# Four-layer GNN stack in raw Bass: per-bank hand-over of the pairwise-layer PSUM tiles among ScalarE, VectorE and TensorE

A Trainium2 kernel in raw Bass, reviewed for correctness before it was run.

## The reference

~~~python
import numpy as np
import jax
import jax.numpy as jnp
def _softmax(x, axis=-1):
    return jax.nn.softmax(x, axis=axis)
def _gelu(x):
    return jax.nn.gelu(x, approximate=True)
def _silu(x):
    return jax.nn.silu(x)
def _sigmoid(x):
    return jax.nn.sigmoid(x)
def _layernorm(x, axis=-1, eps=1e-05):
    m = jnp.mean(x, axis=axis, keepdims=True)
    v = jnp.var(x, axis=axis, keepdims=True)
    return (x - m) / jnp.sqrt(v + eps)
def _scatter_add(tgt, idx, src, axis=0):
    return tgt.at[idx].add(src)
def _segment_sum(src, seg, n):
    return jax.ops.segment_sum(src, seg, n)
kernel_name = 'mk_adj_preln_d4_adj_r2_ebcba3'
def setup_inputs(seed: int=0):
    np.random.seed(seed)
    _w = jnp.asarray
    def _rec_inputs():
        import jax
        import jax.numpy as jnp
        _gk = jax.random.key(seed)
        x = -0.0002928 + 1 * jax.random.normal(jax.random.fold_in(_gk, 1), (64, 128, 128), jnp.float32)
        _w = (1.0 + jnp.arange(128, dtype=jnp.float32)) ** (-0.5)
        _w = _w / _w.mean()
        _pij = jnp.clip(0.125 * _w[:, None] * _w[None, :], 0.0, 1.0)
        _a = jax.random.uniform(jax.random.fold_in(_gk, 2), (64, 128, 128)) < _pij
        _a = jnp.logical_or(_a, jnp.swapaxes(_a, -1, -2))
        _a = jnp.logical_or(_a, jnp.eye(128, dtype=bool))
        _af = _a.astype(jnp.float32)
        _af = _af * jax.random.uniform(jax.random.fold_in(_gk, 3), (64, 128, 128), jnp.float32, 0.05, 1)
        adj = _af
        _nm = jnp.ones((64, 128), dtype=bool)
        nodemask = _nm
        return (x, adj, nodemask)
    x, adj, nodemask = _rec_inputs()
    def _L0_gnn_setup():
        import jax, jax.numpy as jnp
        import numpy as np
        NFEAT, NHID = (128, 128)
        key = jax.random.key(seed)
        k1, k2, k3, k4 = jax.random.split(key, 4)
        x = jax.random.normal(k1, (32, 512, NFEAT), dtype=jnp.float32)
        adj = jax.random.uniform(k2, (32, 512, 512), dtype=jnp.float32)
        bound = 1.0 / np.sqrt(NHID)
        W = jax.random.uniform(k3, (NFEAT, NHID), dtype=jnp.float32, minval=-bound, maxval=bound)
        b = jax.random.uniform(k4, (NHID,), dtype=jnp.float32, minval=-bound, maxval=bound)
        return {'x': x, 'adj': adj, 'W': W, 'b': b}
    _L0_gnn_all = _L0_gnn_setup()
    _L0_gnn_in = {k: v for k, v in _L0_gnn_all.items() if k in ('W', 'b')}
    del _L0_gnn_all
    def _L1_gnn_setup():
        import jax, jax.numpy as jnp
        import numpy as np
        B, S, H, HID = (1, 512, 128, 128)
        LN_EPS = 1e-05
        def _layernorm(y, gamma, beta):
            mu = jnp.mean(y, axis=-1, keepdims=True)
            var = jnp.mean(jnp.square(y - mu), axis=-1, keepdims=True)
            return (y - mu) * jax.lax.rsqrt(var + LN_EPS) * gamma + beta
        key = jax.random.key(seed)
        ks = jax.random.split(key, 8)
        x = jax.random.normal(ks[0], (B, S, H), dtype=jnp.float32)
        adj = jax.random.uniform(ks[1], (B, S, S), dtype=jnp.float32)
        W1 = jax.random.normal(ks[2], (2 * H, HID), dtype=jnp.float32) / np.sqrt(2 * H)
        b1 = jnp.zeros((HID,), dtype=jnp.float32)
        W2 = jax.random.normal(ks[3], (HID, HID), dtype=jnp.float32) / np.sqrt(HID)
        b2 = jnp.zeros((HID,), dtype=jnp.float32)
        gamma = jnp.ones((HID,), dtype=jnp.float32)
        beta = jnp.zeros((HID,), dtype=jnp.float32)
        return {'x': x, 'adj': adj, 'W1': W1, 'b1': b1, 'W2': W2, 'b2': b2, 'gamma': gamma, 'beta': beta}
    _L1_gnn_all = _L1_gnn_setup()
    _L1_gnn_in = {k: v for k, v in _L1_gnn_all.items() if k in ('W1', 'b1', 'W2', 'b2', 'gamma', 'beta')}
    del _L1_gnn_all
    def _L2_gnn_setup():
        import jax, jax.numpy as jnp
        import numpy as np
        BS, N, D_IN, D_OUT = (8, 1024, 128, 128)
        key = jax.random.key(seed)
        k1, k2, k3, k4 = jax.random.split(key, 4)
        x = jax.random.normal(k1, (BS, N, D_IN), dtype=jnp.float32)
        adj = jax.random.uniform(k2, (BS, N, N), dtype=jnp.float32)
        theta = jax.random.normal(k3, (D_IN, D_OUT), dtype=jnp.float32) * (1.0 / np.sqrt(D_OUT))
        bias = jax.random.normal(k4, (D_OUT,), dtype=jnp.float32) * (1.0 / np.sqrt(D_OUT))
        return {'x': x, 'adj': adj, 'theta': theta, 'bias': bias}
    _L2_gnn_all = _L2_gnn_setup()
    _L2_gnn_in = {k: v for k, v in _L2_gnn_all.items() if k in ('theta', 'bias')}
    del _L2_gnn_all
    def _L3_gnn_setup():
        import jax, jax.numpy as jnp
        import numpy as np
        B, N, F, H = (16, 512, 128, 128)
        key = jax.random.key(seed)
        k1, k2, k3, k4, k5 = jax.random.split(key, 5)
        x = jax.random.normal(k1, (B, N, F), dtype=jnp.float32)
        adjacency = (jax.random.uniform(k2, (B, N, N)) < 0.05).astype(jnp.float32)
        node_mask = jax.random.uniform(k3, (B, N)) < 0.9
        W1 = jax.random.normal(k4, (F, H), dtype=jnp.float32) / np.sqrt(F)
        b1 = jnp.zeros((H,), dtype=jnp.float32)
        W2 = jax.random.normal(k5, (H, F), dtype=jnp.float32) / np.sqrt(H)
        b2 = jnp.zeros((F,), dtype=jnp.float32)
        eps = jnp.zeros((1,), dtype=jnp.float32)
        return {'x': x, 'adjacency': adjacency, 'node_mask': node_mask, 'W1': W1, 'b1': b1, 'W2': W2, 'b2': b2, 'eps': eps}
    _L3_gnn_all = _L3_gnn_setup()
    _L3_gnn_in = {k: v for k, v in _L3_gnn_all.items() if k in ('W1', 'b1', 'W2', 'b2', 'eps')}
    del _L3_gnn_all
    return {'x': x, 'adj': adj, 'nodemask': nodemask, 'L0_gnn_W': _L0_gnn_in['W'], 'L0_gnn_b': _L0_gnn_in['b'], 'L1_gnn_W1': _L1_gnn_in['W1'], 'L1_gnn_b1': _L1_gnn_in['b1'], 'L1_gnn_W2': _L1_gnn_in['W2'], 'L1_gnn_b2': _L1_gnn_in['b2'], 'L1_gnn_gamma': _L1_gnn_in['gamma'], 'L1_gnn_beta': _L1_gnn_in['beta'], 'L2_gnn_theta': _L2_gnn_in['theta'], 'L2_gnn_bias': _L2_gnn_in['bias'], 'L3_gnn_W1': _L3_gnn_in['W1'], 'L3_gnn_b1': _L3_gnn_in['b1'], 'L3_gnn_W2': _L3_gnn_in['W2'], 'L3_gnn_b2': _L3_gnn_in['b2'], 'L3_gnn_eps': _L3_gnn_in['eps']}
def reference(x, adj, nodemask, L0_gnn_W, L0_gnn_b, L1_gnn_W1, L1_gnn_b1, L1_gnn_W2, L1_gnn_b2, L1_gnn_gamma, L1_gnn_beta, L2_gnn_theta, L2_gnn_bias, L3_gnn_W1, L3_gnn_b1, L3_gnn_W2, L3_gnn_b2, L3_gnn_eps):
    import jax
    import jax.numpy as jnp
    def _L0_gnn_ref(x, adj, W, b):
        import jax, jax.numpy as jnp
        import numpy as np
        NFEAT, NHID = (128, 128)
        support = jnp.einsum('bnf,fh->bnh', x, W)
        out = jnp.einsum('bnm,bmh->bnh', adj, support) + b
        return jax.nn.relu(out)
    def _L1_gnn_ref(x, adj, W1, b1, W2, b2, gamma, beta):
        import jax, jax.numpy as jnp
        import numpy as np
        B, S, H, HID = (1, 512, 128, 128)
        LN_EPS = 1e-05
        def _layernorm(y, gamma, beta):
            mu = jnp.mean(y, axis=-1, keepdims=True)
            var = jnp.mean(jnp.square(y - mu), axis=-1, keepdims=True)
            return (y - mu) * jax.lax.rsqrt(var + LN_EPS) * gamma + beta
        hi = jnp.einsum('bsh,hk->bsk', x, W1[:H])
        hj = jnp.einsum('bsh,hk->bsk', x, W1[H:])
        h = jax.nn.relu(hi[:, :, None, :] + hj[:, None, :, :] + b1)
        y = jnp.einsum('bijk,kl->bijl', h, W2) + b2
        y = _layernorm(y, gamma, beta)
        out = jnp.einsum('bij,bijh->bih', adj, y)
        return out
    def _L2_gnn_ref(x, adj, theta, bias):
        import jax, jax.numpy as jnp
        import numpy as np
        BS, N, D_IN, D_OUT = (8, 1024, 128, 128)
        n = adj.shape[1]
        adj = adj + jnp.eye(n, dtype=adj.dtype)
        deg = jnp.sum(adj, axis=2)
        d_inv_sqrt = 1.0 / jnp.sqrt(deg)
        adj_norm = adj * d_inv_sqrt[:, :, None] * d_inv_sqrt[:, None, :]
        support = jnp.einsum('bni,io->bno', x, theta)
        out = jnp.einsum('bnm,bmo->bno', adj_norm, support) + bias
        return out
    def _L3_gnn_ref(x, adjacency, node_mask, W1, b1, W2, b2, eps):
        import jax, jax.numpy as jnp
        import numpy as np
        B, N, F, H = (16, 512, 128, 128)
        x_agg = jnp.einsum('bnf,bnm->bmf', x, adjacency)
        h = (1.0 + eps) * x + x_agg
        y = jnp.maximum(h @ W1 + b1, 0.0) @ W2 + b2
        return jnp.where(node_mask[..., None], y, jnp.zeros((), dtype=y.dtype))
    h = jnp.maximum(_layernorm(x, axis=-1), 0.0)
    x = x + _L0_gnn_ref(h, adj, L0_gnn_W, L0_gnn_b)
    h = jnp.maximum(_layernorm(x, axis=-1), 0.0)
    x = x + _L1_gnn_ref(h, adj, L1_gnn_W1, L1_gnn_b1, L1_gnn_W2, L1_gnn_b2, L1_gnn_gamma, L1_gnn_beta)
    h = jnp.maximum(_layernorm(x, axis=-1), 0.0)
    x = x + _L2_gnn_ref(h, adj, L2_gnn_theta, L2_gnn_bias)
    h = jnp.maximum(_layernorm(x, axis=-1), 0.0)
    x = x + _L3_gnn_ref(h, adj, nodemask, L3_gnn_W1, L3_gnn_b1, L3_gnn_W2, L3_gnn_b2, L3_gnn_eps)
    return x
_drawn_inputs = setup_inputs
def setup_inputs(seed=0):
    import zlib
    import numpy as np
    out = dict(_drawn_inputs(seed))
    spreads = {'L1_gnn_b1': (0.0, 0.1),
     'L1_gnn_b2': (0.0, 0.1),
     'L1_gnn_gamma': (1.0, 0.2),
     'L1_gnn_beta': (0.0, 0.1),
     'L3_gnn_b1': (0.0, 2.0),
     'L3_gnn_b2': (0.0, 0.8)}
    factors = {'L0_gnn_b': 4.085, 'L2_gnn_bias': 8.0}
    for name, (base, spread) in spreads.items():
        noise = np.random.default_rng([zlib.crc32(name.encode()), seed]).standard_normal(out[name].shape)
        drawn = base * np.exp(spread * noise) if base else spread * noise
        out[name] = jnp.asarray(drawn.astype(out[name].dtype))
    for name, factor in factors.items():
        out[name] = (out[name] * factor).astype(out[name].dtype)
    return out
~~~

## The kernel before

This version failed with a data race:

~~~text
PsumBankConflict: PSUM bank conflict (core 0): DVE READ(PS) and the earlier Activation READ(PS) both use PSUM bank 0, partitions 0-31, and nothing orders them: the earlier instruction is Activation instruction #277 and engine DVE is only synchronized with Activation instructions through #273. Two engines may not access one 2048-byte PSUM bank within the same 32-partition quadrant at the same time, reads included and whether or not their bytes overlap (here partitions 0-127 on Activation and 0-127 on DVE): the bank is one single-ported RAM per partition and the hardware does not arbitrate. On trn2 the NEFF runs to completion and NRT reports TRAINIUM_NC_ERROR_TYPE_PSUM_COLLISION (NRT_EXEC_COMPLETED_WITH_ERR, code 1004), a colliding read can return corrupted data and a colliding Activation or DVE write is mostly dropped; measured for every pairing of a PE write, an Activation read or write and a DVE read or write in one block, clean across quadrants and across banks. Order the two with a semaphore wait, or put them on different banks. (neuron-cc's scheduler fences such pairs, in a pass concourse does not run; Tile serializes the accesses to each PSUM bank.)
Prior Instruction I-612 : ACT Activation out=[dt.bfloat16@AF0_set+384:[[1024, 128], [1, 128]], dt.float32@VAR_set+7:[[64, 128], [1, 1]]] in=[dt.float32@PS_set+384:[[4096, 128], [1, 128]], 0, 0.08838834764831845, 0] func=ActivationFunctionType.Square  update:S[act_used]++1
[cut]
~~~

~~~python
from contextlib import ExitStack
import concourse.bass as bass
from concourse import mybir
F32 = mybir.dt.float32
BF16 = mybir.dt.bfloat16
F16 = mybir.dt.float16
U8 = mybir.dt.uint8
ALU = mybir.AluOpType
ACT = mybir.ActivationFunctionType
AX = mybir.AxisListType
P = 128
GRAPHS = 64
EPS = 1e-5
NB = 4
CW = NB * P
SLOTS = 2
ROUNDS = GRAPHS // (NB * SLOTS)
CHUNKS = GRAPHS // NB
UG = 8
GW = UG * P
GROUPS = GRAPHS * P // UG
RING = 4
ITERS = GROUPS // RING
GPG = P // UG
QUAD = 4
QUADS = P // QUAD
PARTS = 3
DVE_UNITS = 1
ACT_UNITS = UG - DVE_UNITS
SZ = 64.0
SW = 64.0
def gnn_stack(nc, x, adj, nodemask, w0, b0, w1, b1, w2, b2, gamma, beta, theta, bias2,
              w31, b31, w32, b32, eps3, out):
    a_scratch = nc.dram_tensor("a_scratch", [GRAPHS, PARTS, P, P], BF16, kind="Internal").ap()
    with ExitStack() as ctx:
        def sb(name, shape, dt=F32):
            return ctx.enter_context(nc.sbuf_tensor(name, shape, dt))
        def sem(name):
            return ctx.enter_context(nc.semaphore(name))
        X = sb("X", [P, GRAPHS * P])
        ADJT = sb("ADJT", [P, GRAPHS * P])
        NAT = sb("NAT", [P, GRAPHS * P])
        BT = sb("BT", [P, GRAPHS * P])
        S = sb("S", [P, GRAPHS])
        DINV = sb("DINV", [P, GRAPHS])
        DSQ = sb("DSQ", [P, GRAPHS])
        MASK = sb("MASK", [P, GRAPHS])
        W0 = sb("W0", [P, P]); W1A = sb("W1A", [P, P]); W1B = sb("W1B", [P, P]); W2 = sb("W2", [P, P])
        W2C = sb("W2C", [P, P])
        NW2C = sb("NW2C", [P, P])
        TH = sb("TH", [P, P]); W31 = sb("W31", [P, P]); W32 = sb("W32", [P, P])
        B0R = sb("B0R", [P, P]); B2R = sb("B2R", [P, P]); BETAR = sb("BETAR", [P, P])
        BIAS2R = sb("BIAS2R", [P, P]); B32R = sb("B32R", [P, P])
        B2C = sb("B2C", [P, P])
        B1 = sb("B1", [P, 1]); NB1 = sb("NB1", [P, 1]); B31 = sb("B31", [P, 1])
        GAM = sb("GAM", [P, 1]); E3 = sb("E3", [P, 1]); E3P1 = sb("E3P1", [P, 1]); EPSC = sb("EPSC", [P, 1])
        MEANS = sb("MEANS", [P, 4])
        IDENT = sb("IDENT", [P, P])
        GAMS = sb("GAMS", [P, 1])
        DIAGE = sb("DIAGE", [P, P])
        NHALF = sb("NHALF", [P, UG])
        MRAW = sb("MRAW", [GRAPHS, P], U8); MROW = sb("MROW", [GRAPHS, P])
        SEL = sb("SEL", [P, QUADS, P], BF16)
        def slots(name, shape, dt=F32):
            return [sb(f"{name}{c}", shape, dt) for c in range(SLOTS)]
        ADJ = slots("ADJ", [P, NB, P])
        H = slots("H", [P, NB, P])
        TT = slots("TT", [P, NB, P])
        T1 = slots("T1", [P, NB, P])
        AF = slots("AF", [P, NB, P])
        APART = slots("APART", [P, NB, PARTS, P], BF16)
        ST = slots("ST", [P, NB, 6]); MV = slots("MV", [P, NB, 2])
        SD = slots("SD", [P, NB]); RS = slots("RS", [P, NB]); NM = slots("NM", [P, NB])
        RSD = slots("RSD", [P, NB]); NMD = slots("NMD", [P, NB])
        HID = sb("HID", [P, RING, UG, P])
        AROWS = sb("AROWS", [P, 2, QUAD * P], BF16)
        ZH = sb("ZH", [P, RING, UG, P], F16)
        ZL = sb("ZL", [P, RING, UG, P], F16)
        JUNK = [t[:].rearrange("p b l -> p (b l)").bitcast(BF16).rearrange("p (u l) -> p u l", l=P) for t in AF]
        STZ = sb("STZ", [P, RING, DVE_UNITS, 6])
        VAR = sb("VAR", [P, RING, UG, 2])
        VE = sb("VE", [P, RING, UG]); RSTD = sb("RSTD", [P, RING, UG]); W32F = sb("W32F", [P, RING, UG])
        W16 = sb("W16", [P, RING, UG, 2], F16)
        PS = ctx.enter_context(nc.psum_tensor("PS", [P, 8, 512], F32))
        def bank(c, k):
            return PS[:, 4 * c + k, :].rearrange("p (b l) -> p b l", b=NB)
        def chunk(t, n):
            return t[:, bass.ds(n * CW, CW)].rearrange("p (b l) -> p b l", b=NB)
        def graph_at(base):
            if isinstance(base, int):
                return base * RING // GPG
            return nc.s_assert_within(base >> 2, 0, GRAPHS - 1,
                                      skip_runtime_bounds_check_because="base is below ITERS")
        def rows4(t):
            return t[:, :].rearrange("p (o l) -> p o l", o=1).broadcast_to([P, NB, P])
        def cols4(t, n):
            return t[:, bass.ds(n * NB, NB)].rearrange("p (b o) -> p b o", o=1).broadcast_to([P, NB, P])
        weights_in = sem("weights_in"); passed = sem("passed")
        const_step = sem("const_step"); pool_const = sem("pool_const"); ident_ready = sem("ident_ready")
        setup_step = sem("setup_step"); setup_done = sem("setup_done")
        mask_turned = sem("mask_turned")
        loaded = [sem(f"loaded{c}") for c in range(SLOTS)]
        reloaded = [sem(f"reloaded{c}") for c in range(SLOTS)]
        a_stored = [sem(f"a_stored{c}") for c in range(SLOTS)]
        out_stored = [sem(f"out_stored{c}") for c in range(SLOTS)]
        class Norm:
            def __init__(self, n):
                self.stats, self.var, self.std, self.rstd, self.scale, self.scaled, self.h = (
                    sem(f"ln{n}_{s}") for s in ("stats", "var", "std", "rstd", "scale", "scaled", "h"))
        ln = [Norm(n) for n in range(4)]
        adj_turned = sem("adj_turned"); adjt_kept = sem("adjt_kept"); rowsum = sem("rowsum")
        l0_agg = sem("l0_agg"); l0_agg_copied = sem("l0_agg_copied"); l0_out = sem("l0_out")
        l0_biased = sem("l0_biased"); x1_ready = sem("x1_ready")
        h_turned = sem("h_turned"); h_turned_copied = sem("h_turned_copied")
        ab_ready = sem("ab_ready"); na_kept = sem("na_kept"); b_kept = sem("b_kept")
        a_prod = sem("a_prod"); a_full = sem("a_full"); a_part0 = sem("a_part0")
        a_rest = sem("a_rest"); a_part1 = sem("a_part1"); a_part2 = sem("a_part2")
        rows_in = sem("rows_in"); hid_ready = sem("hid_ready"); z_ready = sem("z_ready")
        zh_ready = sem("zh_ready"); zl_ready = sem("zl_ready")
        act_used = sem("act_used")
        bn_done = sem("bn_done"); var_ready = sem("var_ready")
        weight_step = sem("weight_step"); weight_ready = sem("weight_ready")
        ring_free = sem("ring_free"); u_free = sem("u_free")
        deg_ready = sem("deg_ready"); deg_root = sem("deg_root"); dinv_ready = sem("dinv_ready")
        beta_prod = sem("beta_prod"); beta_added = sem("beta_added"); u_scaled = sem("u_scaled"); u_turned = sem("u_turned")
        x2_ready = sem("x2_ready"); bias_added = sem("bias_added")
        l2_agg = sem("l2_agg"); l2_agg_copied = sem("l2_agg_copied"); l2_out = sem("l2_out")
        l2_normed = sem("l2_normed"); x3_ready = sem("x3_ready")
        l3_agg = sem("l3_agg"); l3_agg_copied = sem("l3_agg_copied"); l3_mid = sem("l3_mid")
        l3_relu = sem("l3_relu"); l3_out = sem("l3_out"); l3_biased = sem("l3_biased")
        l3_masked = sem("l3_masked"); x4_ready = sem("x4_ready")
        WEIGHT_LOADS = 17
        def wait_apart(eng, semaphore, count):
            eng.wait_ge(semaphore, count)
            eng.sem_inc(passed, 1)
        block = ctx.enter_context(nc.Block())
        @block.sync
        def _(sp):
            def column(v):
                return v.rearrange("(p o) -> p o", o=1)
            def everywhere(v):
                return v.rearrange("(o l) -> o l", o=1).broadcast_to([P, P])
            def load(n, c):
                sp.dma_start(chunk(X, n), x[bass.ds(n * NB, NB)].rearrange("b n f -> n b f")).then_inc(loaded[c], 16)
                sp.dma_start(ADJ[c][:], adj[bass.ds(n * NB, NB)].rearrange("b n f -> n b f")).then_inc(loaded[c], 16)
            def store_a(n, c):
                sp.wait_ge(a_part2, n + 1)
                sp.dma_start(a_scratch[bass.ds(n * NB, NB)].rearrange("b t i l -> i (b t) l"),
                             APART[c][:].rearrange("p b t l -> p (b t) l")).then_inc(a_stored[c], 16)
            for c in range(SLOTS):
                load(c, c)
                sp.sem_inc(a_stored[c], 16)
            for dst, src in ((W0, w0), (W1A, w1[0:P]), (W1B, w1[P:2 * P]), (W2, w2), (TH, theta),
                             (W31, w31), (W32, w32), (B0R, everywhere(b0)), (B2R, everywhere(b2)),
                             (BETAR, everywhere(beta)), (BIAS2R, everywhere(bias2)), (B32R, everywhere(b32)),
                             (B1, column(b1)), (B31, column(b31)), (GAM, column(gamma)),
                             (E3, eps3.rearrange("(o l) -> o l", o=1).broadcast_to([P, 1])), (MRAW, nodemask)):
                sp.dma_start(dst[:], src).then_inc(weights_in, 16)
            with sp.Fori(1, ROUNDS) as r:
                for c in range(SLOTS):
                    sp.wait_ge(adj_turned, r * SLOTS + (c + 1 - SLOTS))
                    sp.wait_ge(rowsum, r * SLOTS + (c + 1 - SLOTS))
                    load(r * SLOTS + c, c)
                for c in range(SLOTS):
                    store_a((r - 1) * SLOTS + c, c)
            for c in range(SLOTS):
                store_a((ROUNDS - 1) * SLOTS + c, c)
            for c in range(SLOTS):
                sp.wait_ge(a_stored[c], 16 * (ROUNDS + 1))
            def load_rows(b, slot):
                sp.dma_start(AROWS[0:PARTS * QUADS, slot, :],
                             a_scratch[b].rearrange("t (q s) l -> (t q) (s l)", s=QUAD)).then_inc(rows_in, 16)
            load_rows(0, 0)
            sp.wait_ge(rows_in, 16)
            load_rows(1, 1)
            with sp.Fori(1, GRAPHS // 2) as t:
                for k in range(2):
                    sp.wait_ge(rows_in, t * 32 + 16 * k)
                    sp.wait_ge(z_ready, t * (4 * GPG) + 2 * GPG * (k - 1))
                    load_rows(t * 2 + k, k)
            def reload(n, c):
                sp.dma_start(ADJ[c][:], adj[bass.ds(n * NB, NB)].rearrange("b n f -> n b f")).then_inc(reloaded[c], 16)
            def store_out(n, c):
                sp.wait_ge(x4_ready, n + 1)
                sp.dma_start(out[bass.ds(n * NB, NB)].rearrange("b n f -> n b f"), chunk(X, n)).then_inc(out_stored[c], 16)
            for c in range(SLOTS):
                reload(c, c)
            with sp.Fori(1, ROUNDS) as r:
                for c in range(SLOTS):
                    sp.wait_ge(l3_agg, r * SLOTS + (c + 1 - SLOTS))
                    reload(r * SLOTS + c, c)
                for c in range(SLOTS):
                    store_out((r - 1) * SLOTS + c, c)
            for c in range(SLOTS):
                store_out((ROUNDS - 1) * SLOTS + c, c)
            for c in range(SLOTS):
                sp.wait_ge(out_stored[c], 16 * ROUNDS)
        @block.gpsimd
        def _(pool):
            nc.gpsimd.memset(IDENT[:], 0.0).then_inc(const_step, 1)
            nc.gpsimd.memset(SEL[:], 0.0).then_inc(const_step, 1)
            nc.gpsimd.memset(AROWS[:], 0.0).then_inc(pool_const, 1)
            nc.gpsimd.memset(NHALF[:], -0.5).then_inc(pool_const, 1)
            nc.gpsimd.memset(EPSC[:], EPS).then_inc(pool_const, 1)
            pool.wait_ge(const_step, 2)
            nc.gpsimd.affine_select(out=IDENT[:], in_=IDENT[:], compare_op=ALU.not_equal, fill=1.0, base=0,
                                    pattern=[[-1, P]], channel_multiplier=1).then_inc(ident_ready, 1)
            for t in range(PARTS):
                pool.wait_ge(const_step, 2 + t)
                nc.gpsimd.affine_select(out=SEL[:], in_=SEL[:], compare_op=ALU.not_equal, fill=1.0, base=-QUADS * t,
                                        pattern=[[-1, QUADS], [0, P]], channel_multiplier=1).then_inc(const_step, 1)
            pool.wait_ge(adjt_kept, CHUNKS)
            pool.wait_ge(pool_const, 3)
            with pool.Fori(0, ITERS) as it:
                for s in range(RING):
                    g1 = it * RING + (s + 1)
                    pool.wait_ge(act_used, it * (2 * RING) + 2 * (s + 1))
                    wait_apart(pool, var_ready, g1)
                    nc.gpsimd.tensor_scalar(VE[:, s], VAR[:, s, :, 1], 1.0 / (SZ * SZ * SW * SW), EPS / (SW * SW),
                                            ALU.mult, ALU.add).then_inc(weight_step, 1)
                    pool.wait_ge(weight_step, it * (3 * RING) + (3 * s + 1))
                    nc.gpsimd.tensor_tensor(RSTD[:, s], VE[:, s], NHALF[:], ALU.pow).then_inc(weight_step, 1)
                    pool.wait_ge(weight_step, it * (3 * RING) + (3 * s + 2))
                    turned = ADJT[:, bass.ds(it * (RING * UG) + s * UG, UG)]
                    nc.gpsimd.tensor_tensor(W32F[:, s], RSTD[:, s], turned, ALU.mult)
                    nc.gpsimd.tensor_tensor(W16[:, s, :, 0], RSTD[:, s], turned, ALU.mult).then_inc(weight_step, 1)
                    pool.wait_ge(weight_step, it * (3 * RING) + (3 * s + 3))
                    nc.gpsimd.tensor_tensor(W16[:, s, :, 1], W32F[:, s], W16[:, s, :, 0],
                                            ALU.subtract).then_inc(weight_ready, 1)
            with pool.Fori(0, ROUNDS) as r:
                for c in range(SLOTS):
                    n = r * SLOTS + c
                    if c == 0:
                        pool.wait_ge(rowsum, CHUNKS)
                    nc.gpsimd.tensor_tensor(T1[c][:], rows4(BETAR), cols4(S, n), ALU.mult).then_inc(beta_prod, 1)
                for c in range(SLOTS):
                    n = r * SLOTS + c
                    pool.wait_ge(beta_prod, n + 1)
                    nc.gpsimd.tensor_tensor(chunk(X, n), chunk(X, n), T1[c][:], ALU.add).then_inc(beta_added, 1)
                for c in range(SLOTS):
                    n = r * SLOTS + c
                    wait_apart(pool, ln[2].h, n + 1)
                    nc.gpsimd.tensor_tensor(chunk(X, n), chunk(X, n), rows4(BIAS2R), ALU.add).then_inc(bias_added, 1)
                pool.wait_ge(x4_ready, r * SLOTS + SLOTS)
        @block.scalar
        def _(act):
            def norm_std(L, c, n):
                act.wait_ge(L.var, n + 1)
                nc.scalar.activation(SD[c][:], MV[c][:, :, 1], ACT.Sqrt, bias=EPSC[:, 0:1]).then_inc(L.std, 1)
            def norm_relu(L, c, n, rs, nm, ready):
                wait_apart(act, ready, n + 1)
                for b in range(NB):
                    ins = nc.scalar.activation(H[c][:, b, :], X[:, bass.ds(n * CW + b * P, P)], ACT.Relu,
                                               bias=nm[c][:, b:b + 1], scale=rs[c][:, b:b + 1])
                ins.then_inc(L.h, 1)
            act.wait_ge(pool_const, 3)
            act.wait_ge(setup_done, 1)
            with act.Fori(0, ROUNDS) as r:
                for c in range(SLOTS):
                    n = r * SLOTS + c
                    act.wait_ge(adj_turned, n + 1)
                    nc.scalar.activation(chunk(ADJT, n), bank(c, 0), ACT.Copy).then_inc(adjt_kept, 1)
                for c in range(SLOTS):
                    norm_std(ln[0], c, r * SLOTS + c)
                for c in range(SLOTS):
                    norm_relu(ln[0], c, r * SLOTS + c, RS, NM, ln[0].scale)
                for c in range(SLOTS):
                    n = r * SLOTS + c
                    act.wait_ge(l0_agg, n + 1)
                    nc.scalar.activation(TT[c][:], bank(c, 1), ACT.Copy).then_inc(l0_agg_copied, 1)
                for c in range(SLOTS):
                    norm_std(ln[1], c, r * SLOTS + c)
                for c in range(SLOTS):
                    norm_relu(ln[1], c, r * SLOTS + c, RS, NM, ln[1].scale)
                for c in range(SLOTS):
                    n = r * SLOTS + c
                    act.wait_ge(h_turned, n + 1)
                    nc.scalar.activation(TT[c][:], bank(c, 3), ACT.Copy).then_inc(h_turned_copied, 1)
                for c in range(SLOTS):
                    n = r * SLOTS + c
                    act.wait_ge(ab_ready, n + 1)
                    nc.scalar.activation(H[c][:], bank(c, 0), ACT.Identity, bias=NB1[:, 0:1], scale=-1.0)
                    nc.scalar.activation(chunk(NAT, n), bank(c, 0), ACT.Identity, bias=NB1[:, 0:1],
                                         scale=-1.0).then_inc(na_kept, 1)
                for c in range(SLOTS):
                    n = r * SLOTS + c
                    act.wait_ge(a_full, n + 1)
                    act.wait_ge(a_stored[c], r * 16 + 16)
                    nc.scalar.activation(APART[c][:, :, 0, :], AF[c][:], ACT.Copy).then_inc(a_part0, 1)
                for c in range(SLOTS):
                    n = r * SLOTS + c
                    act.wait_ge(a_rest, n + 1)
                    nc.scalar.activation(APART[c][:, :, 1, :], T1[c][:], ACT.Copy).then_inc(a_part1, 1)
            with act.Fori(0, ITERS) as it:
                for s in range(RING):
                    zb = 2 * (s % 2)
                    act.wait_ge(z_ready, it * (2 * RING) + 2 * (s + 1))
                    act.wait_ge(ring_free, it * RING + (s + 1))
                    nc.scalar.activation(ZH[:, s].rearrange("p u l -> p (u l)"),
                                         PS[:, zb:zb + 2, :].rearrange("p a l -> p (a l)"), ACT.Copy).then_inc(zh_ready, 1)
                    for u in range(ACT_UNITS):
                        ins = nc.scalar.activation(JUNK[s % 2][:, u, :], PS[:, zb + u // QUAD, (u % QUAD) * P:(u % QUAD + 1) * P],
                                                   ACT.Square, scale=float(P) ** -0.5,
                                                   accum_out=VAR[:, s, u, 1:2])
                        if u in (QUAD - 1, ACT_UNITS - 1):
                            ins.then_inc(act_used, 1)
            act.wait_ge(deg_ready, 1)
            nc.scalar.activation(DSQ[:], DINV[:], ACT.Sqrt).then_inc(deg_root, 1)
            act.wait_ge(u_free, GROUPS // 2 + 2)
            with act.Fori(0, ROUNDS) as r:
                for c in range(SLOTS):
                    n = r * SLOTS + c
                    nc.scalar.activation(AF[c][:], chunk(NAT, n), ACT.Copy, scale=GAMS[:, 0:1]).then_inc(u_scaled, 1)
                for c in range(SLOTS):
                    norm_std(ln[2], c, r * SLOTS + c)
                for c in range(SLOTS):
                    norm_relu(ln[2], c, r * SLOTS + c, RSD, NMD, ln[2].scaled)
                for c in range(SLOTS):
                    n = r * SLOTS + c
                    act.wait_ge(l2_agg, n + 1)
                    nc.scalar.activation(TT[c][:], bank(c, 1), ACT.Copy).then_inc(l2_agg_copied, 1)
                for c in range(SLOTS):
                    norm_std(ln[3], c, r * SLOTS + c)
                for c in range(SLOTS):
                    norm_relu(ln[3], c, r * SLOTS + c, RS, NM, ln[3].scale)
                for c in range(SLOTS):
                    n = r * SLOTS + c
                    act.wait_ge(l3_agg, n + 1)
                    nc.scalar.activation(TT[c][:], bank(c, 3), ACT.Copy).then_inc(l3_agg_copied, 1)
                for c in range(SLOTS):
                    n = r * SLOTS + c
                    act.wait_ge(l3_mid, n + 1)
                    nc.scalar.activation(AF[c][:], bank(c, 0), ACT.Relu, bias=B31[:, 0:1]).then_inc(l3_relu, 1)
        @block.vector
        def _(dve):
            def norm_stats(L, c, n):
                for b in range(NB):
                    ins = nc.vector.bn_stats(ST[c][:, b, :], X[:, bass.ds(n * CW + b * P, P)])
                ins.then_inc(L.stats, 1)
            def norm_var(L, c, n):
                wait_apart(dve, L.stats, n + 1)
                for b in range(NB):
                    ins = nc.vector.bn_aggr(MV[c][:, b, :], ST[c][:, b, :])
                ins.then_inc(L.var, 1)
            def norm_rstd(L, c, n):
                dve.wait_ge(L.std, n + 1)
                nc.vector.reciprocal(RS[c][:], SD[c][:]).then_inc(L.rstd, 1)
            def norm_shift(L, c, n):
                dve.wait_ge(L.rstd, n + 1)
                nc.vector.scalar_tensor_tensor(out=NM[c][:], in0=MV[c][:, :, 0], scalar=-1.0, in1=RS[c][:],
                                               op0=ALU.mult, op1=ALU.mult).then_inc(L.scale, 1)
            dve.wait_ge(weights_in, 16 * WEIGHT_LOADS)
            nc.vector.tensor_reduce(MEANS[:, 0:1], W2[:], AX.X, ALU.add)
            nc.vector.tensor_reduce(MEANS[:, 1:2], B2R[:], AX.X, ALU.add)
            nc.vector.tensor_scalar(NB1[:], B1[:], -1.0, None, ALU.mult)
            nc.vector.tensor_copy(MROW[:], MRAW[:])
            nc.vector.tensor_scalar(E3P1[:], E3[:], 1.0, None, ALU.add).then_inc(setup_step, 1)
            dve.wait_ge(setup_step, 1)
            nc.vector.tensor_scalar(MEANS[:, 2:4], MEANS[:, 0:2], 1.0 / P, None, ALU.mult).then_inc(setup_step, 1)
            dve.wait_ge(setup_step, 2)
            dve.wait_ge(ident_ready, 1)
            nc.vector.tensor_scalar(W2C[:], W2[:], MEANS[:, 2:3], SZ, ALU.subtract, ALU.mult)
            nc.vector.tensor_scalar(NW2C[:], W2[:], MEANS[:, 2:3], -SZ, ALU.subtract, ALU.mult)
            nc.vector.tensor_scalar(B2C[:], B2R[:], MEANS[:, 3:4], SZ, ALU.subtract, ALU.mult)
            nc.vector.tensor_scalar(GAMS[:], GAM[:], 1.0 / (SZ * SW), None, ALU.mult)
            nc.vector.tensor_scalar(DIAGE[:], IDENT[:], E3P1[:, 0:1], None, ALU.mult).then_inc(setup_done, 1)
            with dve.Fori(0, ROUNDS) as r:
                for c in range(SLOTS):
                    dve.wait_ge(loaded[c], r * 32 + 32)
                    norm_stats(ln[0], c, r * SLOTS + c)
                for c in range(SLOTS):
                    norm_var(ln[0], c, r * SLOTS + c)
                for c in range(SLOTS):
                    n = r * SLOTS + c
                    nc.vector.tensor_reduce(S[:, bass.ds(n * NB, NB)], ADJ[c][:], AX.X, ALU.add).then_inc(rowsum, 1)
                for c in range(SLOTS):
                    norm_rstd(ln[0], c, r * SLOTS + c)
                for c in range(SLOTS):
                    norm_shift(ln[0], c, r * SLOTS + c)
                for c in range(SLOTS):
                    n = r * SLOTS + c
                    dve.wait_ge(l0_out, n + 1)
                    nc.vector.tensor_tensor(T1[c][:], bank(c, 2), rows4(B0R), ALU.add).then_inc(l0_biased, 1)
                for c in range(SLOTS):
                    n = r * SLOTS + c
                    dve.wait_ge(l0_biased, n + 1)
                    nc.vector.scalar_tensor_tensor(out=chunk(X, n), in0=T1[c][:], scalar=0.0, in1=chunk(X, n),
                                                   op0=ALU.max, op1=ALU.add).then_inc(x1_ready, 1)
                for c in range(SLOTS):
                    wait_apart(dve, x1_ready, r * SLOTS + (c + 1))
                    norm_stats(ln[1], c, r * SLOTS + c)
                for c in range(SLOTS):
                    norm_var(ln[1], c, r * SLOTS + c)
                for c in range(SLOTS):
                    norm_rstd(ln[1], c, r * SLOTS + c)
                for c in range(SLOTS):
                    norm_shift(ln[1], c, r * SLOTS + c)
                for c in range(SLOTS):
                    n = r * SLOTS + c
                    dve.wait_ge(ab_ready, n + 1)
                    nc.vector.tensor_copy(chunk(BT, n), bank(c, 1)).then_inc(b_kept, 1)
                for c in range(SLOTS):
                    n = r * SLOTS + c
                    dve.wait_ge(a_prod, n + 1)
                    nc.vector.tensor_tensor(AF[c][:], bank(c, 2), rows4(B2C), ALU.add).then_inc(a_full, 1)
                for c in range(SLOTS):
                    n = r * SLOTS + c
                    dve.wait_ge(a_part0, n + 1)
                    nc.vector.tensor_tensor(T1[c][:], AF[c][:], APART[c][:, :, 0, :], ALU.subtract).then_inc(a_rest, 1)
                for c in range(SLOTS):
                    n = r * SLOTS + c
                    dve.wait_ge(a_part1, n + 1)
                    nc.vector.tensor_tensor(APART[c][:, :, 2, :], T1[c][:], APART[c][:, :, 1, :],
                                            ALU.subtract).then_inc(a_part2, 1)
            def hidden(cols, graph, slot):
                a = NAT[:, bass.ds(cols, UG)].rearrange("p (u o) -> p u o", o=1).broadcast_to([P, UG, P])
                b = BT[:, bass.ds(graph * P, P)].rearrange("p (o j) -> p o j", o=1).broadcast_to([P, UG, P])
                nc.vector.tensor_tensor(HID[:, slot], a, b, ALU.max).then_inc(hid_ready, 1)
            def keep_u(it, pair):
                dve.wait_ge(ring_free, it * RING + (2 * pair + 2 + RING))
                nc.vector.tensor_reduce(NAT[:, bass.ds(it * (RING * UG) + pair * 2 * UG, 2 * UG)],
                                        PS[:, 6 + pair, 0:4 * UG].rearrange("p (i t) -> p i t", t=2),
                                        AX.X, ALU.add).then_inc(u_free, 1)
            def group(it, s, ahead, keep):
                if ahead:
                    hidden(it * (RING * UG) + (s + 2) * UG, graph_at(it + (s + 2) // RING), (s + 2) % RING)
                zb = 2 * (s % 2)
                dve.wait_ge(zh_ready, it * RING + (s + 1))
                nc.vector.tensor_tensor(ZL[:, s].rearrange("p u l -> p (u l)"),
                                        PS[:, zb:zb + 2, :].rearrange("p a l -> p (a l)"),
                                        ZH[:, s].rearrange("p u l -> p (u l)"), ALU.subtract).then_inc(zl_ready, 1)
                for u in range(DVE_UNITS):
                    col = (ACT_UNITS + u) % QUAD * P
                    ins = nc.vector.bn_stats(STZ[:, s, u, :], PS[:, zb + 1, col:col + P])
                ins.then_inc(bn_done, 1)
                if keep and s % 2 == 0:
                    keep_u(it - 1, s // 2)
                wait_apart(dve, bn_done, it * RING + (s + 1))
                for u in range(DVE_UNITS):
                    ins = nc.vector.bn_aggr(VAR[:, s, ACT_UNITS + u, :], STZ[:, s, u, :])
                ins.then_inc(var_ready, 1)
            dve.sem_inc(u_free, 2)
            dve.wait_ge(na_kept, CHUNKS)
            dve.wait_ge(b_kept, CHUNKS)
            hidden(0, 0, 0)
            hidden(UG, 0, 1)
            for s in range(RING):
                group(0, s, True, False)
            with dve.Fori(1, ITERS - 1) as it:
                for s in range(RING):
                    group(it, s, True, True)
            for s in range(RING):
                group(ITERS - 1, s, s + 2 < RING, True)
            for pair in range(2):
                keep_u(ITERS - 1, pair)
            dve.wait_ge(rowsum, CHUNKS)
            nc.vector.tensor_scalar(DINV[:], S[:], 1.0, None, ALU.add).then_inc(deg_ready, 1)
            dve.wait_ge(deg_root, 1)
            nc.vector.reciprocal(DINV[:], DSQ[:]).then_inc(dinv_ready, 1)
            dve.wait_ge(mask_turned, 1)
            nc.vector.tensor_copy(MASK[:], PS[:, 7, 0:GRAPHS]).then_inc(setup_step, 1)
            with dve.Fori(0, ROUNDS) as r:
                for c in range(SLOTS):
                    n = r * SLOTS + c
                    dve.wait_ge(u_turned, n + 1)
                    dve.wait_ge(beta_added, n + 1)
                    nc.vector.tensor_tensor(chunk(X, n), chunk(X, n), bank(c, 0), ALU.add).then_inc(x2_ready, 1)
                for c in range(SLOTS):
                    wait_apart(dve, x2_ready, r * SLOTS + (c + 1))
                    norm_stats(ln[2], c, r * SLOTS + c)
                for c in range(SLOTS):
                    norm_var(ln[2], c, r * SLOTS + c)
                for c in range(SLOTS):
                    norm_rstd(ln[2], c, r * SLOTS + c)
                for c in range(SLOTS):
                    norm_shift(ln[2], c, r * SLOTS + c)
                for c in range(SLOTS):
                    n = r * SLOTS + c
                    dve.wait_ge(ln[2].scale, n + 1)
                    dve.wait_ge(dinv_ready, 1)
                    nc.vector.tensor_tensor(RSD[c][:], RS[c][:], DINV[:, bass.ds(n * NB, NB)], ALU.mult)
                    nc.vector.tensor_tensor(NMD[c][:], NM[c][:], DINV[:, bass.ds(n * NB, NB)],
                                            ALU.mult).then_inc(ln[2].scaled, 1)
                for c in range(SLOTS):
                    n = r * SLOTS + c
                    dve.wait_ge(l2_out, n + 1)
                    nc.vector.tensor_tensor(T1[c][:], bank(c, 2), cols4(DINV, n), ALU.mult).then_inc(l2_normed, 1)
                for c in range(SLOTS):
                    n = r * SLOTS + c
                    dve.wait_ge(l2_normed, n + 1)
                    dve.wait_ge(bias_added, n + 1)
                    nc.vector.tensor_tensor(chunk(X, n), T1[c][:], chunk(X, n), ALU.add).then_inc(x3_ready, 1)
                for c in range(SLOTS):
                    wait_apart(dve, x3_ready, r * SLOTS + (c + 1))
                    norm_stats(ln[3], c, r * SLOTS + c)
                for c in range(SLOTS):
                    norm_var(ln[3], c, r * SLOTS + c)
                for c in range(SLOTS):
                    norm_rstd(ln[3], c, r * SLOTS + c)
                for c in range(SLOTS):
                    norm_shift(ln[3], c, r * SLOTS + c)
                for c in range(SLOTS):
                    n = r * SLOTS + c
                    dve.wait_ge(l3_out, n + 1)
                    nc.vector.tensor_tensor(T1[c][:], bank(c, 1), rows4(B32R), ALU.add).then_inc(l3_biased, 1)
                for c in range(SLOTS):
                    n = r * SLOTS + c
                    dve.wait_ge(l3_biased, n + 1)
                    dve.wait_ge(setup_step, 3)
                    nc.vector.tensor_tensor(T1[c][:], T1[c][:], cols4(MASK, n), ALU.mult).then_inc(l3_masked, 1)
                for c in range(SLOTS):
                    n = r * SLOTS + c
                    dve.wait_ge(l3_masked, n + 1)
                    nc.vector.tensor_tensor(chunk(X, n), T1[c][:], chunk(X, n), ALU.add).then_inc(x4_ready, 1)
        @block.tensor
        def _(pe):
            def four(dst, c, lhs, rhs, *more):
                pairs = [(lhs, rhs), *more]
                for b in range(NB):
                    for k, (l, m) in enumerate(pairs):
                        ins = nc.tensor.matmul(dst[:, b, :], l(b), m(b), start=(k == 0), stop=(k == len(pairs) - 1))
                return ins
            def graph_of(t, n):
                return lambda b: t[:, bass.ds(n * CW + b * P, P)]
            pe.wait_ge(ident_ready, 1)
            pe.wait_ge(setup_done, 1)
            with pe.Fori(0, ROUNDS) as r:
                for c in range(SLOTS):
                    n = r * SLOTS + c
                    pe.wait_ge(loaded[c], r * 32 + 32)
                    for b in range(NB):
                        ins = nc.tensor.transpose(bank(c, 0)[:, b, :], ADJ[c][:, b, :], IDENT[:])
                    ins.then_inc(adj_turned, 1)
                for c in range(SLOTS):
                    n = r * SLOTS + c
                    pe.wait_ge(adjt_kept, n + 1)
                    pe.wait_ge(ln[0].h, n + 1)
                    four(bank(c, 1), c, lambda b: H[c][:, b, :], graph_of(ADJT, n)).then_inc(l0_agg, 1)
                for c in range(SLOTS):
                    n = r * SLOTS + c
                    pe.wait_ge(l0_agg_copied, n + 1)
                    four(bank(c, 2), c, lambda b: TT[c][:, b, :], lambda b: W0[:]).then_inc(l0_out, 1)
                for c in range(SLOTS):
                    n = r * SLOTS + c
                    pe.wait_ge(ln[1].h, n + 1)
                    for b in range(NB):
                        ins = nc.tensor.transpose(bank(c, 3)[:, b, :], H[c][:, b, :], IDENT[:])
                    ins.then_inc(h_turned, 1)
                for c in range(SLOTS):
                    n = r * SLOTS + c
                    pe.wait_ge(h_turned_copied, n + 1)
                    ht = TT[c][:].rearrange("p b l -> p (b l)")
                    nc.tensor.matmul(PS[:, 4 * c, :], W1A[:], ht, start=True, stop=True)
                    nc.tensor.matmul(PS[:, 4 * c + 1, :], W1B[:], ht, start=True, stop=True).then_inc(ab_ready, 1)
                for c in range(SLOTS):
                    n = r * SLOTS + c
                    pe.wait_ge(na_kept, n + 1)
                    for b in range(NB):
                        ins = nc.tensor.matmul(bank(c, 2)[:, b, :], H[c][:, b, :], NW2C[:], start=True, stop=True)
                    ins.then_inc(a_prod, 1)
                pe.wait_ge(b_kept, r * SLOTS + SLOTS)
                pe.wait_ge(a_full, r * SLOTS + SLOTS)
            def product(base, k, first=False):
                graph = graph_at(base)
                if k == 0:
                    pe.wait_ge(rows_in, graph * 16 + 16)
                pe.wait_ge(hid_ready, base * RING + (k + 1))
                for q in range(2):
                    if not first:
                        pe.wait_ge(act_used, base * (2 * RING) + (2 * k - 3 + q))
                        pe.wait_ge((zl_ready, bn_done)[q], base * RING + (k - 1))
                    zq = PS[:, 2 * (k % 2) + q, :]
                    nc.tensor.matmul(zq, SEL[:, bass.ds((base & 3) * (2 * RING) + (2 * k + q), 1), :].rearrange("p o j -> p (o j)"),
                                     AROWS[:, bass.ds(graph & 1, 1), :].rearrange("p o l -> p (o l)"),
                                     start=True, stop=False, skip_group_check=True)
                    for u in range(QUAD):
                        ins = nc.tensor.matmul(zq[:, u * P:(u + 1) * P], HID[:, k, QUAD * q + u, :], W2C[:],
                                               start=False, stop=(u == QUAD - 1), skip_group_check=True)
                    ins.then_inc(z_ready, 1)
            def weighted_sum(base, k):
                pe.wait_ge(weight_ready, base * RING + (k + 1))
                pe.wait_ge(zl_ready, base * RING + (k + 1))
                if k % 2 == 0:
                    pe.wait_ge(u_free, base * 2 + (k // 2 + 1))
                for u in range(UG):
                    col = 2 * ((k % 2) * UG + u)
                    nc.tensor.matmul(PS[:, 6 + k // 2, col:col + 2], ZH[:, k, u, :], W16[:, k, u, :],
                                     start=True, stop=False, skip_group_check=True)
                    ins = nc.tensor.matmul(PS[:, 6 + k // 2, col:col + 1], ZL[:, k, u, :], W16[:, k, u, 0:1],
                                           start=False, stop=True, skip_group_check=True)
                ins.then_inc(ring_free, 1)
            pe.wait_ge(pool_const, 3)
            pe.wait_ge(const_step, 2 + PARTS)
            pe.sem_inc(ring_free, RING)
            product(0, 0, first=True)
            product(0, 1, first=True)
            product(0, 2)
            with pe.Fori(0, ITERS - 1) as it:
                for s in range(RING):
                    product(it + (s + 3) // RING, (s + 3) % RING)
                    weighted_sum(it, s)
            product(ITERS - 1, RING - 1)
            for s in range(RING):
                weighted_sum(ITERS - 1, s)
            pe.wait_ge(act_used, 2 * GROUPS)
            pe.wait_ge(bn_done, GROUPS)
            pe.wait_ge(u_free, GROUPS // 2 + 2)
            nc.tensor.transpose(PS[:, 7, 0:GRAPHS], MROW[:], IDENT[0:GRAPHS, 0:GRAPHS]).then_inc(mask_turned, 1)
            pe.wait_ge(setup_step, 3)
            with pe.Fori(0, ROUNDS) as r:
                for c in range(SLOTS):
                    n = r * SLOTS + c
                    pe.wait_ge(u_scaled, n + 1)
                    for b in range(NB):
                        ins = nc.tensor.transpose(bank(c, 0)[:, b, :], AF[c][:, b, :], IDENT[:])
                    ins.then_inc(u_turned, 1)
                for c in range(SLOTS):
                    n = r * SLOTS + c
                    pe.wait_ge(ln[2].h, n + 1)
                    four(bank(c, 1), c, lambda b: H[c][:, b, :], graph_of(ADJT, n),
                         (lambda b: H[c][:, b, :], lambda b: IDENT[:])).then_inc(l2_agg, 1)
                for c in range(SLOTS):
                    n = r * SLOTS + c
                    pe.wait_ge(l2_agg_copied, n + 1)
                    four(bank(c, 2), c, lambda b: TT[c][:, b, :], lambda b: TH[:]).then_inc(l2_out, 1)
                for c in range(SLOTS):
                    n = r * SLOTS + c
                    pe.wait_ge(ln[3].h, n + 1)
                    pe.wait_ge(reloaded[c], r * 16 + 16)
                    four(bank(c, 3), c, lambda b: H[c][:, b, :], lambda b: ADJ[c][:, b, :],
                         (lambda b: H[c][:, b, :], lambda b: DIAGE[:])).then_inc(l3_agg, 1)
                for c in range(SLOTS):
                    n = r * SLOTS + c
                    pe.wait_ge(l3_agg_copied, n + 1)
                    nc.tensor.matmul(PS[:, 4 * c, :], W31[:], TT[c][:].rearrange("p b l -> p (b l)"),
                                     start=True, stop=True).then_inc(l3_mid, 1)
                for c in range(SLOTS):
                    n = r * SLOTS + c
                    pe.wait_ge(l3_relu, n + 1)
                    four(bank(c, 1), c, lambda b: AF[c][:, b, :], lambda b: W32[:]).then_inc(l3_out, 1)
                pe.wait_ge(l3_biased, r * SLOTS + SLOTS)
_ARGS = ["x", "adj", "nodemask", "L0_gnn_W", "L0_gnn_b", "L1_gnn_W1", "L1_gnn_b1", "L1_gnn_W2", "L1_gnn_b2",
         "L1_gnn_gamma", "L1_gnn_beta", "L2_gnn_theta", "L2_gnn_bias", "L3_gnn_W1", "L3_gnn_b1", "L3_gnn_W2",
         "L3_gnn_b2", "L3_gnn_eps"]
def kernel(**inputs):
    import numpy as _np
    import concourse.bacc as _bacc
    from concourse import mybir as _mybir
    from concourse.bass_utils import run_bass_kernel_spmd as _run
    nc = _bacc.Bacc("TRN2", target_bir_lowering=False, num_devices=1)
    arrays, args = {}, []
    for name in _ARGS:
        a = _np.ascontiguousarray(inputs[name])
        if a.dtype == _np.bool_:
            a = a.view(_np.uint8)
        arrays[f"in_{name}"] = a
        args.append(nc.dram_tensor(f"in_{name}", a.shape, _mybir.dt.from_np(a.dtype), kind="ExternalInput").ap())
    out = nc.dram_tensor("out_x", (GRAPHS, P, P), F32, kind="ExternalOutput").ap()
    gnn_stack(nc, *args, out)
    r = _run(nc, [arrays], core_ids=[0])
    return r.results[0]["out_x"]
~~~

## The change

The pairwise layer keeps each group's z tile in two PSUM banks, which ScalarE copies to fp16 and squares while VectorE takes the fp16 residual. The change splits the residual into one subtraction per bank, each issued after ScalarE reports through `act_used` that it has finished with that bank, and it places the `hidden` of the group two ahead between the two halves. TensorE then takes a bank back on VectorE's own signals, `zl_ready` for the first bank and `bn_done` for the second, so the separate `zh_ready` semaphore and the direct `act_used` waits on TensorE go away.

~~~diff
--- before.py
+++ after.py
@@ -115,9 +115,9 @@
         ab_ready = sem("ab_ready"); na_kept = sem("na_kept"); b_kept = sem("b_kept")
         a_prod = sem("a_prod"); a_full = sem("a_full"); a_part0 = sem("a_part0")
         a_rest = sem("a_rest"); a_part1 = sem("a_part1"); a_part2 = sem("a_part2")
         rows_in = sem("rows_in"); hid_ready = sem("hid_ready"); z_ready = sem("z_ready")
-        zh_ready = sem("zh_ready"); zl_ready = sem("zl_ready")
+        zl_ready = sem("zl_ready")
         act_used = sem("act_used")
         bn_done = sem("bn_done"); var_ready = sem("var_ready")
         weight_step = sem("weight_step"); weight_ready = sem("weight_ready")
         ring_free = sem("ring_free"); u_free = sem("u_free")
@@ -296,9 +296,9 @@
                     zb = 2 * (s % 2)
                     act.wait_ge(z_ready, it * (2 * RING) + 2 * (s + 1))
                     act.wait_ge(ring_free, it * RING + (s + 1))
                     nc.scalar.activation(ZH[:, s].rearrange("p u l -> p (u l)"),
-                                         PS[:, zb:zb + 2, :].rearrange("p a l -> p (a l)"), ACT.Copy).then_inc(zh_ready, 1)
+                                         PS[:, zb:zb + 2, :].rearrange("p a l -> p (a l)"), ACT.Copy)
                     for u in range(ACT_UNITS):
                         ins = nc.scalar.activation(JUNK[s % 2][:, u, :], PS[:, zb + u // QUAD, (u % QUAD) * P:(u % QUAD + 1) * P],
                                                    ACT.Square, scale=float(P) ** -0.5,
                                                    accum_out=VAR[:, s, u, 1:2])
@@ -421,15 +421,19 @@
                 nc.vector.tensor_reduce(NAT[:, bass.ds(it * (RING * UG) + pair * 2 * UG, 2 * UG)],
                                         PS[:, 6 + pair, 0:4 * UG].rearrange("p (i t) -> p i t", t=2),
                                         AX.X, ALU.add).then_inc(u_free, 1)
             def group(it, s, ahead, keep):
+                def low_part(q):
+                    dve.wait_ge(act_used, it * (2 * RING) + (2 * s + 1 + q))
+                    units = slice(QUAD * q, QUAD * (q + 1))
+                    nc.vector.tensor_tensor(ZL[:, s, units].rearrange("p u l -> p (u l)"), PS[:, zb + q, :],
+                                            ZH[:, s, units].rearrange("p u l -> p (u l)"),
+                                            ALU.subtract).then_inc(zl_ready, 1)
+                zb = 2 * (s % 2)
+                low_part(0)
                 if ahead:
                     hidden(it * (RING * UG) + (s + 2) * UG, graph_at(it + (s + 2) // RING), (s + 2) % RING)
-                zb = 2 * (s % 2)
-                dve.wait_ge(zh_ready, it * RING + (s + 1))
-                nc.vector.tensor_tensor(ZL[:, s].rearrange("p u l -> p (u l)"),
-                                        PS[:, zb:zb + 2, :].rearrange("p a l -> p (a l)"),
-                                        ZH[:, s].rearrange("p u l -> p (u l)"), ALU.subtract).then_inc(zl_ready, 1)
+                low_part(1)
                 for u in range(DVE_UNITS):
                     col = (ACT_UNITS + u) % QUAD * P
                     ins = nc.vector.bn_stats(STZ[:, s, u, :], PS[:, zb + 1, col:col + P])
                 ins.then_inc(bn_done, 1)
@@ -565,11 +569,12 @@
                 if k == 0:
                     pe.wait_ge(rows_in, graph * 16 + 16)
                 pe.wait_ge(hid_ready, base * RING + (k + 1))
                 for q in range(2):
-                    if not first:
-                        pe.wait_ge(act_used, base * (2 * RING) + (2 * k - 3 + q))
-                        pe.wait_ge((zl_ready, bn_done)[q], base * RING + (k - 1))
+                    if not first and q == 0:
+                        pe.wait_ge(zl_ready, base * (2 * RING) + (2 * k - 3))
+                    if not first and q == 1:
+                        pe.wait_ge(bn_done, base * RING + (k - 1))
                     zq = PS[:, 2 * (k % 2) + q, :]
                     nc.tensor.matmul(zq, SEL[:, bass.ds((base & 3) * (2 * RING) + (2 * k + q), 1), :].rearrange("p o j -> p (o j)"),
                                      AROWS[:, bass.ds(graph & 1, 1), :].rearrange("p o l -> p (o l)"),
                                      start=True, stop=False, skip_group_check=True)
@@ -578,9 +583,9 @@
                                                start=False, stop=(u == QUAD - 1), skip_group_check=True)
                     ins.then_inc(z_ready, 1)
             def weighted_sum(base, k):
                 pe.wait_ge(weight_ready, base * RING + (k + 1))
-                pe.wait_ge(zl_ready, base * RING + (k + 1))
+                pe.wait_ge(zl_ready, base * (2 * RING) + (2 * k + 2))
                 if k % 2 == 0:
                     pe.wait_ge(u_free, base * 2 + (k // 2 + 1))
                 for u in range(UG):
                     col = 2 * ((k % 2) * UG + u)
@@ -601,9 +606,8 @@
                     weighted_sum(it, s)
             product(ITERS - 1, RING - 1)
             for s in range(RING):
                 weighted_sum(ITERS - 1, s)
-            pe.wait_ge(act_used, 2 * GROUPS)
             pe.wait_ge(bn_done, GROUPS)
             pe.wait_ge(u_free, GROUPS // 2 + 2)
             nc.tensor.transpose(PS[:, 7, 0:GRAPHS], MROW[:], IDENT[0:GRAPHS, 0:GRAPHS]).then_inc(mask_turned, 1)
             pe.wait_ge(setup_step, 3)
~~~

## The check

The check is the build for the chip, then a run in the instruction-level simulator with its race detector on. The run must end, and the outputs must be finite and agree with the reference within bounds. The ways it can end:

A. it passes
B. a data race: two accesses to the same memory (SBUF, PSUM or DRAM) that nothing orders, a PSUM bank conflict among them
C. a semaphore race: a wait that different increments can meet, or an increment or clear that is not ordered with a wait and can change what the wait sees
D. deadlock or hang: instructions wait on each other for ever, whether the build finds the cycle, the simulator stops, or the run times out
E. NaN or inf turns up in an output or on the way
F. wrong values: finite, but they differ from the reference by more than the check allows
G. a read of memory that was never written or still holds another tile's data, or an access out of bounds
H. the build refuses the kernel: no space, an operand or instruction that the hardware rules do not allow, or a check of the builder such as low-precision accumulation
I. the chip stops the program with an error

## The review, before the run

Write g = it*4+s. The earlier run stopped at ScalarE instruction #277. The first phase issues 34 ScalarE instructions in each of 8 rounds (272), so #277 lies in group 0. Everything after that point is untested and is reviewed here too.

**Changed pipeline, PSUM**
- ScalarE reads bank `zb` in the ZH copy and squares u=0..3, then raises `act_used` to 2g+1. Squares u=4..6 read only `zb+1`, then it reaches 2g+2.
- `low_part(q)` waits for 2g+1+q and reads only `PS[:, zb + q, :]`. `bn_stats` follows `low_part(1)`. The reported collision is closed. The Trainium skill's PSUM page forbids two engines in one bank and quadrant even for two reads, and that no longer happens here.
- `product` for group g, q=0, waits `zl_ready` ≥ 2g-3 = 2(g-2)+1. For q=1 it waits `bn_done` ≥ g-1, which is `bn_stats` of g-2. Both carry ScalarE's order through VectorE's `act_used` wait.
- The dropped final `act_used` wait is covered by `pe.wait_ge(bn_done, GROUPS)`.
- Banks 6 and 7 alternate through `u_free` and `ring_free`. Safe.

**Counts and progress**
- `zl_ready` rises by 2 per group, and `weighted_sum` waits 2g+2. The first trips need `zl_ready` ≥ 1 and `bn_done` ≥ 1 at `product(0, 2)`, which group 0 supplies.
- `product(g+3)` needs VectorE group g+1. That needs ScalarE g+1, which needs `ring_free` ≥ g+2, i.e. `weighted_sum(g-3)`, earlier in TensorE order.
- `keep_u` in group g needs `weighted_sum(g-3)`. There is no cycle.
- Each of these semaphores has one producing engine.

**SBUF rings**
- ZH, ZL, VAR and W16 are reused four groups later, behind `act.wait_ge(ring_free, …)`, which VectorE and Pool inherit through `act_used`.
- `hidden(g+2)` overwrites the slot of g-2 after `act_used` 2g+1, hence after `product(g)`. Safe.
- JUNK aliases AF. Only ScalarE touches it in this phase.

**Shapes and numerics**
- Each half is [128, 512] on both sides, with one PSUM input. `zb` is assigned before `low_part` is called.
- z is scaled by 64, within fp16 range, and the hi/lo split is intact. W2C and B2C are centred, so the mean square is the variance.
- AROWS rows 96–127 are zeroed. No unwritten read was found.

**Last phase**
- H, TT, RS/NM, T1, X and the PSUM banks each have a chain of waits: `l3_biased` for TensorE, `x4_ready` for Pool, `u_turned` for VectorE.
- AF deserves the least trust. At the end of a round ScalarE writes AF[c] with `nc.scalar.activation(AF[c][:], bank(c, 0), ACT.Relu, …).then_inc(l3_relu, 1)`. TensorE then waits `l3_relu` and reads it in `four(bank(c, 1), c, lambda b: AF[c][:, b, :], lambda b: W32[:])`.
- The next round of ScalarE opens with `nc.scalar.activation(AF[c][:], chunk(NAT, n), ACT.Copy, scale=GAMS[:, 0:1])` and has no wait before it.
- With r=0, ScalarE's last wait is `l3_mid` ≥ 2, the matmul for c=1. TensorE issues both `l3_mid` matmuls before `l3_out` for c=0. ScalarE is therefore not ordered after either `l3_out`.
- In the other direction, TensorE's `l3_relu` wait does not cover the later write.
- Only the Relu for c=1 separates the AF[0] write from the four fp32 matmuls still reading AF[0]. For AF[1] only the AF[0] copy separates them.
- The engine-local `Fori` gives no barrier across engines, as the differing trip ranges show. A wait on `l3_out` (or `x4_ready`) before the second and later `u_scaled` copies is missing.

The detector reports by ordering, not by luck of timing. It should stop on this AF write/read pair at the start of round 1 of the last phase, before any output comparison.

Chances: A 0.16, B 0.74, C 0.02, D 0.02, E 0.01, F 0.02, G 0.01, H 0.01, I 0.01.
Forecast: B

## The result

The version failed with a data race.

~~~text
RaceCondition: Single-core race (core 0)
WRITE(AF0) without proper synchronization with prior op READ(AF0) which is PE instruction #27028, but this WRITE is only synchronized with PE instructions through #27027.
Prior Instruction I-2028 :  PE Matmult wait:S[l3_relu]>=R[PE_tmp_1909] out=[dt.float32@PS_set+512:[[4096, 128], [1, 128]]] in=[dt.float32@W32_set:[[128, 128], [1, 128]], dt.float32@AF0_set:[[512, 128], [1, 128]]] start_tensor_calc=True stop_tensor_calc=True tile_size=(128, 128) tile_position=(0, 0) 
Current Instruction I-676 : ACT Activation out=[dt.float32@AF0_set:[[512, 128], [1, 512]]] in=[dt.float32@NAT_set:R[Activation_tmp_674][[8192, 128], [1, 512]], 0, dt.float32@GAMS_set:[[1, 128], [1, 1]], 0] func=ActivationFunctionType.Copy  update:S[u_scaled]++1
~~~

## The repair

A later version passed the same check. Against the failing version:

~~~diff
--- before.py
+++ after.py
@@ -331,6 +331,7 @@
                     n = r * SLOTS + c
                     act.wait_ge(l3_mid, n + 1)
                     nc.scalar.activation(AF[c][:], bank(c, 0), ACT.Relu, bias=B31[:, 0:1]).then_inc(l3_relu, 1)
+                act.wait_ge(l3_out, r * SLOTS + SLOTS)
         @block.vector
         def _(dve):
             def norm_stats(L, c, n):
~~~

## Why

**The fault.** In the last phase ScalarE ends each round by filling AF, with `nc.scalar.activation(AF[c][:], bank(c, 0), ACT.Relu, bias=B31[:, 0:1]).then_inc(l3_relu, 1)`. TensorE waits on `l3_relu` and reads it in `four(bank(c, 1), c, lambda b: AF[c][:, b, :], lambda b: W32[:]).then_inc(l3_out, 1)`. ScalarE's next round opens by overwriting the same buffer: `nc.scalar.activation(AF[c][:], chunk(NAT, n), ACT.Copy, scale=GAMS[:, 0:1]).then_inc(u_scaled, 1)`. In the loop body no wait stands before that line, and ScalarE's waits in the round before end at `l3_mid`, so nothing orders the new write after the old read.

**The numbers in the message.** Count TensorE matmuls and transposes from one.
- The first phase issues 22 per chunk (4+4+4+4+2+4), so 44 per round and 352 over 8 rounds.
- The pairwise phase issues 10 in `product` and 16 in `weighted_sum` for each of 1024 groups, which is 26,624.
- The mask transpose is one more, giving 26,977.
- Round 0 of the last phase then issues 8 for `u_turned`, 16 for `l2_agg`, 8 for `l2_out`, 16 for `l3_agg` and 2 for `l3_mid`, which is 50.

The second `l3_mid` matmul is therefore #27027, and the first `l3_out` matmul of c=0 is #27028. These are the two numbers in the message. The operands agree: `out` at `PS_set+512` is bank 1, the data is AF0 from its start, and the wait is on `l3_relu`.

ScalarE's last wait in round 0 is `act.wait_ge(l3_mid, n + 1)` with n=1, that is `l3_mid` ≥ 2. It proves TensorE has passed #27027 and nothing more. ScalarE then runs the Relu for c=1, wraps, and issues the AF0 copy of round 1. The printed write has an `update` and no `wait`, as the source shows.

TensorE's wait on `l3_relu` orders the read after the Relu's write. It does not order the later overwrite after the read.

**What the change had to do with it.** The lines of the change are not involved. The AF write and read are the same in the version before. That version stopped on a VectorE read that conflicted with ScalarE #277, which is the fourth Square of group 0: 272 instructions of the first phase, one ZH copy, then u=0 to 3. The last phase was never reached. This run got past the pairwise phase and exposed the next missing order.

**The repair.** The one added line is `act.wait_ge(l3_out, r * SLOTS + SLOTS)` at the end of ScalarE's round. TensorE raises `l3_out` once per chunk, on the last of the four matmuls, so the value 2r+2 means both chunks' reads of AF are done. The TensorE page of the Trainium skill says matmuls start and end in program order, so an increment on the last one covers the earlier three.

The wait cannot block its own producer. Both `l3_relu` increments it depends on come before it in ScalarE's order. It is a real ordering, so it cures the race on AF0. It also covers AF1, which had the same gap and which this run did not reach.

The later version passed the same check, so that check found no further fault in it. The evidence does not settle what the failing version's output would have been, because the run stopped at the race.

## On a chip

It can fail there too: the Architecture page of the Trainium skill says engines run independently and that unsynchronised access to the same memory is a real hazard, so ScalarE could overwrite AF while TensorE still reads it and layer 3 would get silently wrong values. The one ScalarE activation in between is the Relu of c=1 (for AF0) or the AF0 copy (for AF1), and no chip run is shown, so how often it would strike is not settled.

## The review in hindsight

The review was right in the letter, the buffer, the two instructions and the trip. The deciding step was to leave the changed phase and ask, for the buffers of the last phase, which waits order their reuse. For AF it found that "ScalarE's last wait is `l3_mid` ≥ 2, the matmul for c=1" and that both `l3_mid` matmuls precede the first `l3_out` matmul. That is the gap between #27027 and #27028.

It also noted that the earlier run stopped in group 0, so that everything later was untested. That is why an unchanged phase was traced at all. Its proposed wait on `l3_out` is the signal the repair uses, though the repair places it at the end of the round instead of before the copy. Its clearance of the pairwise phase is borne out, since this run passed through it and the later version passed the check.

## What to carry to other kernels

When a run stops at its first race, the code after that point has not been checked, so a fix there should be reviewed together with everything downstream, unchanged lines included. For a buffer written at the top of a loop body and read at the bottom, find the wait that the writer itself performs, directly or through another engine's signal, on the reader's completion across the wrap. The reader's wait on the writer orders only the other direction, and a wait on an earlier instruction of the reading engine says nothing about a later one.
